# A change to a kernel

A Trainium2 kernel in raw Bass. Each change is traced through the code before it is run; then its result is given, and at the end why.

## The inputs

From the reference program:

~~~python
kernel_name = 'mk_decoder_preln_d2_seqx_r8_0bd736'
~~~

The reference program's inputs, by name, type and shape:

~~~text
x: float32 [16, 256, 128]
ctx_512: float32 [16, 64, 64]
L0_attn_in_proj_w: float32 [512, 128]
L0_attn_conv_w: float32 [256, 1, 4]
L0_attn_conv_b: float32 [256]
L0_attn_x_proj_w: float32 [40, 256]
L0_attn_dt_proj_w: float32 [256, 8]
L0_attn_dt_proj_b: float32 [256]
L0_attn_A_log: float32 [256, 16]
L0_attn_D: float32 [256]
L0_attn_out_proj_w: float32 [128, 256]
L0_attn_gate_w: float32 [8, 128]
L0_attn_w1: float32 [8, 512, 128]
L0_attn_w2: float32 [8, 128, 512]
L0_xattn_Wk: float32 [128, 128]
L0_xattn_bk: float32 [128]
L0_xattn_Wq: float32 [128, 128]
L0_xattn_bq: float32 [128]
L0_xattn_Wv: float32 [128, 128]
L0_xattn_bv: float32 [128]
L0_xattn_Wck: float32 [64, 128]
L0_xattn_bck: float32 [128]
L0_xattn_Wcq: float32 [128, 128]
L0_xattn_bcq: float32 [128]
L0_xattn_Wcv: float32 [64, 128]
L0_xattn_bcv: float32 [128]
L0_xattn_Wp: float32 [128, 128]
L0_xattn_bp: float32 [128]
L0_ffn_clip_x: float32 [1]
L0_ffn_clip_down: float32 [1]
L0_ffn_w_gate: float32 [352, 128]
L0_ffn_w_up: float32 [352, 128]
L0_ffn_w_down: float32 [128, 352]
L1_attn_w_in: float32 [128, 128]
L1_attn_w_out: float32 [128, 128]
L1_attn_w_gate: float32 [128, 128]
L1_attn_b_gate: float32 [128]
L1_attn_log_decay: float32 [64]
L1_attn_frequency: float32 [64]
L1_attn_coupling: float32 [4, 16, 16]
L1_attn_w_mlp1: float32 [512, 128]
L1_attn_b_mlp1: float32 [512]
L1_attn_w_mlp2: float32 [128, 512]
L1_attn_b_mlp2: float32 [128]
L1_attn_ln1_g: float32 [128]
L1_attn_ln1_b: float32 [128]
L1_attn_ln2_g: float32 [128]
L1_attn_ln2_b: float32 [128]
L1_xattn_ln1_g: float32 [128]
L1_xattn_ln1_b: float32 [128]
L1_xattn_ln2_g: float32 [128]
L1_xattn_ln2_b: float32 [128]
L1_xattn_a1_wq: float32 [16, 128, 32]
L1_xattn_a1_wk: float32 [16, 128, 32]
L1_xattn_a1_wv: float32 [16, 128, 32]
L1_xattn_a1_li1_w: float32 [512, 128]
L1_xattn_a1_li1_b: float32 [128]
L1_xattn_a1_lnx_g: float32 [128]
L1_xattn_a1_lnx_b: float32 [128]
L1_xattn_a1_lny_g: float32 [128]
L1_xattn_a1_lny_b: float32 [128]
L1_xattn_a1_ln3_g: float32 [128]
L1_xattn_a1_ln3_b: float32 [128]
L1_xattn_a1_li2_w: float32 [128, 512]
L1_xattn_a1_li2_b: float32 [512]
L1_xattn_a1_li3_w: float32 [512, 128]
L1_xattn_a1_li3_b: float32 [128]
L1_xattn_a2_wq: float32 [16, 128, 32]
L1_xattn_a2_wk: float32 [16, 64, 32]
L1_xattn_a2_wv: float32 [16, 64, 32]
L1_xattn_a2_li1_w: float32 [512, 128]
L1_xattn_a2_li1_b: float32 [128]
L1_xattn_a2_lnx_g: float32 [128]
L1_xattn_a2_lnx_b: float32 [128]
L1_xattn_a2_lny_g: float32 [64]
L1_xattn_a2_lny_b: float32 [64]
L1_xattn_a2_ln3_g: float32 [128]
L1_xattn_a2_ln3_b: float32 [128]
L1_xattn_a2_li2_w: float32 [128, 512]
L1_xattn_a2_li2_b: float32 [512]
L1_xattn_a2_li3_w: float32 [512, 128]
L1_xattn_a2_li3_b: float32 [128]
L1_ffn_Wr: float32 [8, 128]
L1_ffn_W1: float32 [8, 512, 128]
L1_ffn_W2: float32 [8, 128, 256]
~~~

## The kernel

This version passes the check below. Parts that the changes do not touch are left out, as marked.

~~~python
import itertools
import math
from contextlib import ExitStack
import concourse.bass as bass
from concourse import mybir
F32 = mybir.dt.float32
BF16 = mybir.dt.bfloat16
I32 = mybir.dt.int32
U32 = mybir.dt.uint32
ACT = mybir.ActivationFunctionType
ALU = mybir.AluOpType
AX_X = mybir.AxisListType.X
P = 128
NB, L = 16, 256
NT = NB * L // P
TB = L // P
C = 128
EPS = 1e-5
HOLES, BLANKS, SPILL = 17, 16, 2048
def wait(eng, sem, value):
    if isinstance(value, int) and value <= 0:
        return
    eng.wait_ge(sem, value)
# ... lines 24 to 71 left out
    def sb(self, name, shape, dt=F32):
        return self.ctx.enter_context(self.nc.sbuf_tensor(self.prefix + name, shape, dt))
# ... lines 74 to 78 left out
def load_all(sp, sem, pairs):
    for dst, src in pairs:
        sp.dma_start(dst, src).then_inc(sem, 16)
    return 16 * len(pairs)
class Norm:
# ... lines 84 to 100 left out
    def rows(self, nc, ve, st, turn, src, dst):
        self.stats(nc, ve, st, turn, src)
        self.scaled(nc, ve, st, turn, src, dst)
# ... lines 104 to 124 left out
def layout1(i, np):
    w1 = i["L0_attn_w1"].reshape(8, 4, P, C)
# ... lines 127 to 147 left out
def mamba(nc, xres, x2, ident, dram):
# ... lines 149 to 152 left out
    with ExitStack() as ctx:
        sc = Scope(nc, ctx, "s1_")
# ... lines 155 to 209 left out
        S = {n: sc.sem(n) for n in names}
        block = ctx.enter_context(nc.Block())
        def rows(buf, t):
            return buf[:, TB * t:TB * t + TB, :] if isinstance(t, int) else buf[:, bass.ds(t * TB, TB), :]
# ... lines 214 to 234 left out
        def _(pool):
            pool.memset(sel[:], 0.0).then_inc(S["zeroed"], 1)
            pool.memset(xnT[:, 0:TAPS - 1], 0.0).then_inc(S["zeroed"], 1)
            for c in range(2):
                pool.memset(decay[c][:, :, 0:1], 0.0).then_inc(S["zeroed"], 1)
            pool.wait_ge(S["zeroed"], 4)
# ... lines 241 to 246 left out
            st = Steps(pool, S["pool_step"])
# ... lines 248 to 297 left out
        def _(ac):
# ... lines 299 to 346 left out
            def soft(t):
# ... lines 348 to 358 left out
                nc.scalar.activation(part[:], em[:], ACT.Copy, bias=1.0).then_inc(S["kept_part"], 1)
                ac.wait_ge(S["kept_part"], 2 * t + 1)
                nc.scalar.activation(part[:], part[:], ACT.Copy, bias=-1.0).then_inc(S["kept_part"], 1)
            def logarithm(t):
                wait(ac, S["delta_ready"], t)
                nc.scalar.activation(lg[:], em[:], ACT.Ln, bias=1.0).then_inc(S["lg_ready"], 1)
            def decays(t, c, lo, hi):
                if c == 0:
                    ac.wait_ge(S["delta_ready"], t + 1)
                    if isinstance(t, int) and t == 0:
                        ac.wait_ge(S["setup"], 2)
                        ac.wait_ge(S["zeroed"], 4)
# ... lines 371 to 508 left out
        def _(ve):
            ve.wait_ge(S["setup"], 1)
            nc.vector.tensor_scalar(aneg[:], aneg[:], -1.0, None, ALU.mult).then_inc(S["setup"], 1)
            st = Steps(ve, S["step"])
# ... lines 513 to 529 left out
            def grow(t):
                ve.wait_ge(S["h_ready"], t + 1)
                nc.vector.tensor_tensor(rows(xres, t), rows(xres, t), h[:], ALU.add).then_inc(S["grown"], 1)
# ... lines 533 to 604 left out
def mlp(nc, xres, ident, dram, tag, src, dst):
    G = 4
    N = NT // G
    W = G * P
    H = 4
    with ExitStack() as ctx:
        sc = Scope(nc, ctx, tag)
        w1 = sc.sb("w1", [P, H, P])
# ... lines 613 to 625 left out
        S = {n: sc.sem(n) for n in names}
# ... lines 627 to 630 left out
        def rows(buf, t):
            return buf[:, G * t:G * t + G, :] if isinstance(t, int) else buf[:, bass.ds(t * G, G), :]
# ... lines 633 to 651 left out
        def _(ac):
# ... lines 653 to 659 left out
            ac.wait_ge(S["loaded"], 48)
            for t, s in groups(ac):
# ... lines 662 to 664 left out
                for c in range(H):
                    ac.wait_ge(S["hidden"], t * H + c + 1)
                    nc.scalar.activation(act[s][:, c, :], hidP[c][:], ACT.Gelu, bias=b1[:, c:c + 1]).then_inc(S["acted"], 1)
        @block.tensor
        def _(pe):
# ... lines 670 to 676 left out
            def hid(t, s):
                pe.wait_ge(S["xT_ready"], t + 1)
                for c in range(H):
                    wait(pe, S["acted"], (t - 1) * H + c + 1)
                    nc.tensor.matmul(hidP[c][:], w1[:, c, :], xT[s][:], start=True, stop=True).then_inc(S["hidden"], 1)
# ... lines 682 to 690 left out
            pe.wait_ge(S["loaded"], 48)
# ... lines 692 to 699 left out
        def _(ve):
            st = Steps(ve, S["step"])
# ... lines 702 to 710 left out
            def take(t, s):
                ve.wait_ge(S["out"], t + 1)
                st.sync()
                nc.vector.tensor_tensor(rows(dst, t), rows(dst, t), outP[s][:], ALU.add).then_inc(S["out_used"], 1)
# ... lines 715 to 717 left out
            ve.wait_ge(S["loaded"], 48)
# ... lines 719 to 728 left out
class Prepare:
    def __init__(self, nc, sc, src, hat, dst, affine, twice, add_to):
        self.nc, self.src, self.hat, self.dst, self.affine, self.twice, self.add_to = nc, src, hat, dst, affine, twice, add_to
# ... lines 732 to 736 left out
    def loads(self):
# ... lines 738 to 741 left out
    def rows(self, buf, b):
        return buf[:, TB * b:TB * b + TB, :] if isinstance(b, int) else buf[:, bass.ds(b * TB, TB), :]
# ... lines 744 to 746 left out
    def step(self, ve, st, b, k):
# ... lines 748 to 766 left out
def attend_self(nc, ident, dram, tag, hat, base, dst, kind, D, ln, bias, src, affine=None, twice=False):
    PAIRS, QUADS = 8, 4
    WIDE = D == 32
    SCALE = 1.0 / math.sqrt(D)
    OC = 16 * D
    OT = OC // P
# ... lines 773 to 778 left out
    with ExitStack() as ctx:
        sc = Scope(nc, ctx, tag)
        wq = sc.sb("wq", [P, 4, P])
# ... lines 782 to 788 stand in the diff
        bv = sc.sb("bv", [P, 2])
        bvw = [sc.sb(f"bvw{i}", [P, P]) for i in range(2)]
# ... lines 791 to 807 left out
        oU = sc.sb("oU", [P, OT, L])
        oT = sc.sb("oT", [P, OT, L])
        scoreP = [sc.ps(f"scoreP{i}", [P, 2, 512]) for i in range(2)]
        probP = sc.ps("probP", [P, 2, 512])
        oP = sc.ps("oP", [P, 2, L])
# ... lines 813 to 819 stand in the diff
        made = {n: sc.sem("made_" + n) for n in items}
        used = {n: sc.sem("used_" + n) for n in items}
        prep = Prepare(nc, sc, src, hat, base if affine else None, affine, twice, None)
        block = ctx.enter_context(nc.Block())
        def rows(buf, t):
            return buf[:, TB * t:TB * t + TB, :] if isinstance(t, int) else buf[:, bass.ds(t * TB, TB), :]
# ... lines 826 to 833 left out
        def cap(x):
            return min(x, NB) if isinstance(x, int) else x
        def earlier(t, s, p, d):
            if p >= d:
                return t, s, p - d
            return None if first(t) else (t - 1, 1 - s, p - d + PAIRS)
# ... lines 840 to 846 stand in the diff
            AT_B = {}
        def at(table, t, s, p, doing):
            for n, d in table.get(p, []):
                if (d < 0 and first(t)) or (d > 0 and last(t)):
# ... lines 851 to 857 stand in the diff
            loads += [(lnw[:], dram[tag + "ln"])]
        loads += prep.loads()
        LOADED = 16 * len(loads)
        @block.sync
        def _(sp):
            load_all(sp, S["loaded"], loads)
        @block.gpsimd
        def _(pool):
# ... lines 866 to 876 left out
            if not WIDE:
                for s in range(2):
                    pool.memset(v[s][:], 0.0).then_inc(S["zeroed"], 1)
            st = Steps(pool, S["pool_step"])
# ... lines 881 to 883 left out
            def stage_in(t, s):
                wait(pool, used["T"], t - 1)
                pool.wait_ge(prep.hat_ready, t + 1)
                st.hold(cell)
                nc.gpsimd.tensor_copy(hs[s][:], rows(hat, t)).then_inc(S["staged"], 1)
            def expand(t):
                pool.wait_ge(S["recip"], t + 1)
                wait(pool, made[RL], t)
# ... lines 892 to 912 left out
        def _(ac):
            ac.wait_ge(S["loaded"], LOADED)
            if kind == "causal":
                nc.scalar.activation(ident16[:], ident[:], ACT.Copy).then_inc(S["ident16_ready"], 1)
            if bias:
                nc.scalar.activation(bqs[:], bq[:], ACT.Copy, scale=SCALE).then_inc(S["bias_ready"], 1)
                for i in range(2):
                    nc.scalar.activation(bvw[i][:], ident[:], ACT.Identity, scale=0.0, bias=bv[:, i:i + 1]
                                         ).then_inc(S["values_spread"], 1)
                ac.wait_ge(S["bias_ready"], 1)
# ... lines 923 to 931 stand in the diff
                        nc.scalar.activation(xqT[:], itemP[:, 0:L], ACT.Identity, scale=lnw[:, 0:1], bias=lnw[:, 1:2])
                        ins = nc.scalar.activation(xkT[:], itemP[:, 0:L], ACT.Identity, scale=lnw[:, 2:3], bias=lnw[:, 3:4])
                    else:
                        ins = nc.scalar.activation(xqT[:], itemP[:, 0:L], ACT.Copy)
                elif n in ("Q0", "Q1"):
                    half = int(n[1])
                    wait(ac, S["scores"], (b - 1) * PAIRS + 4 + 4 * half)
                    i = 2 * half
                    if bias:
                        for c in range(2):
                            ins = nc.scalar.activation(q[:, i + c, :], itemP[:, c * L:c * L + L], ACT.Identity, scale=SCALE, bias=bqs[:, i + c:i + c + 1])
                    else:
                        ins = nc.scalar.activation(q[:, i:i + 2, :].rearrange("p c l -> p (c l)"), itemP[:], ACT.Copy, scale=SCALE)
                elif n in ("K0", "K1"):
                    half = int(n[1])
                    wait(ac, S["scores"], (b - 1) * PAIRS + 4 + 4 * half)
                    i = 2 * half
                    if bias:
                        for c in range(2):
                            ins = nc.scalar.activation(k[:, i + c, :], itemP[:, c * L:c * L + L], ACT.Identity, bias=bk[:, i + c:i + c + 1])
                    else:
                        ins = nc.scalar.activation(k[:, i:i + 2, :].rearrange("p c l -> p (c l)"), itemP[:], ACT.Copy)
                elif WIDE:
                    wait(ac, S["pv"], (b - 1) * QUADS)
                    ins = nc.scalar.activation(v[s][:, int(n[1]), :], itemP[:], ACT.Copy)
                else:
                    wait(ac, S["pv"], (b - 1) * QUADS)
                    for kt in range(TB):
                        spread = v[s][:, kt, :].rearrange("p (c x) -> p c x", x=P + D)[:, :, 0:P].rearrange("p c (j e) -> p c j e", e=32)[:, :, :, 0:D]
                        ins = nc.scalar.activation(spread, itemP[:, kt * P:kt * P + P].rearrange("p (c j d) -> p c j d", c=4, j=4), ACT.Copy)
                ins.then_inc(used[n], 1)
            def exps(t, s, p):
# ... lines 964 to 968 left out
                ac.wait_ge(S["maxed"], n + 1)
# ... lines 970 to 974 left out
            def o_take(t, c):
                if WIDE:
                    ac.wait_ge(S["pv"], t * QUADS + c + 1)
                    wait(ac, used["R0" if c < 2 else "R1"], t)
                    nc.scalar.activation(oU[:, c, :], oP[:, c % 2, :], ACT.Copy).then_inc(S["o_out"], 1)
                elif c == 3:
                    ac.wait_ge(S["pv"], t * QUADS + QUADS)
                    wait(ac, used["R0"], t)
                    nc.scalar.activation(oU[:, 0, :], oP[:, 0, :], ACT.Copy).then_inc(S["o_out"], 1)
            for n in ("T", "Q0", "K0"):
                take(n, 0, 0)
            for t, s in batches(ac):
                for p in range(PAIRS):
# ... lines 988 to 990 left out
                            o_take(e[0], e[2] // 2)
                    at(AT_A, t, s, p, take)
# ... lines 993 to 998 stand in the diff
            if kind == "causal":
                pe.wait_ge(S["ident16_ready"], 1)
# ... lines 1001 to 1010 stand in the diff
                              "T": [("L", b - 1), ("K1", b)], "Q0": [("T", b + 1)], "K0": [("Q0", b + 1)]}[n]
                for m, c in before:
                    wait(pe, used[m], c)
                if n == "T":
                    pe.wait_ge(S["staged"], b + 1)
                    for g in range(TB):
                        ins = nc.tensor.transpose(itemP[:, g * P:g * P + P], hs[s][:, g, :], ident[:])
                elif n in ("Q0", "Q1"):
                    for c in range(2):
                        ins = nc.tensor.matmul(itemP[:, c * L:c * L + L], wq[:, 2 * int(n[1]) + c, :], xqT[:], start=True, stop=True)
                elif n in ("K0", "K1"):
                    for c in range(2):
                        ins = nc.tensor.matmul(itemP[:, c * L:c * L + L], wk[:, 2 * int(n[1]) + c, :], xkT[:], start=True, stop=True)
                elif n in ("V0", "V1"):
                    for g in ([int(n[1])] if WIDE else range(TB)):
                        out = itemP[:, 0:OC] if WIDE else itemP[:, g * P:g * P + P]
                        ins = nc.tensor.matmul(out, xkT[:, g * P:g * P + P], wv[:], start=True, stop=True)
                elif n in ("R0", "R1"):
                    pe.wait_ge(S["expanded"], b + 1)
# ... lines 1030 to 1035 stand in the diff
                            ins = nc.tensor.matmul(itemP[:, g * P:g * P + P], oT[:, c, g * P:g * P + P], wo[:, c, :], start=(c == 0), stop=(c == OT - 1))
                ins.then_inc(made[n], 1)
            def scores(t, s, p):
                i = p % 2
                c = p // 2
                if p == 0:
                    pe.wait_ge(used["Q0"], t + 1)
                    pe.wait_ge(used["K0"], t + 1)
                if p == 4:
                    pe.wait_ge(used["Q1"], t + 1)
                    pe.wait_ge(used["K1"], t + 1)
# ... lines 1047 to 1061 left out
                ins.then_inc(S["scores"], 1)
# ... lines 1063 to 1070 left out
            def pv(t, s, quad):
                pe.wait_ge(S["probT_ready"], t * PAIRS + 2 * quad + 2)
                if quad == 0:
                    pe.wait_ge(used[VL], t + 1)
# ... lines 1075 to 1096 left out
            for n in ("T", "Q0", "K0"):
                if n != "T":
                    pe.wait_ge(used["T"], 1)
# ... lines 1100 to 1102 left out
            for t, s in batches(pe):
                for p in range(PAIRS):
                    scores(t, s, p)
                    at(AT_A, t, s, p, make)
# ... lines 1107 to 1109 left out
                    at(AT_B, t, s, p, make)
                    e = earlier(t, s, p, 2)
                    if e and e[2] % 2 == 1:
# ... lines 1113 to 1119 stand in the diff
            st = Steps(ve, S["step"])
            st.begin(0)
            if kind == "after":
                ve.wait_ge(S["masks"], 2)
            def maxes(t, s, p):
                i = p % 2
                n = t * PAIRS + p
                ve.wait_ge(S["scores"], n + 1)
# ... lines 1128 to 1134 left out
                ins.then_inc(S["maxed"], 1)
            def turn_out(t, s, p):
# ... lines 1137 to 1141 left out
                else:
                    nc.vector.tensor_tensor(probT[i][:], probP[:, :, 0:3 * P], mask[:].unsqueeze(1).to_broadcast([P, 2, 3 * P]),
                                            ALU.mult).then_inc(S["probT_ready"], 1)
            def recip(t, s):
                ve.wait_ge(S["exped"], t * PAIRS + PAIRS)
# ... lines 1147 to 1158 stand in the diff
                    return
                wait(ve, made["L"], b)
                half = int(n[1])
                ve.wait_ge(S["o_out"], b * 4 + 2 * half + 2 if WIDE else b + 1)
                w = 2 if WIDE else 1
                nc.vector.tensor_tensor(oT[:, w * half:w * half + w, :], oU[:, w * half:w * half + w, :],
                                        itemP[:, 0:w * L].rearrange("p (c l) -> p c l", c=w), ALU.mult).then_inc(used[n], 1)
            if affine:
                ve.wait_ge(S["loaded"], LOADED)
            for n in range(prep.norms + 1):
                prep.step(ve, st, 0, n)
            ve.wait_ge(S["loaded"], LOADED)
            if bias:
                ve.wait_ge(S["values_out"], 1)
                nc.vector.tensor_tensor(bo[:], bo[:], oP[:, 0, 0:C], ALU.add).then_inc(S["bo_ready"], 1)
                ve.wait_ge(S["bo_ready"], 1)
            for t, s in batches(ve):
                st.begin(t)
                for p in range(PAIRS):
# ... lines 1178 to 1183 left out
                    at(AT_A, t, s, p, take)
                    at(AT_B, t, s, p, take)
                    if p <= prep.norms and not last(t):
# ... lines 1187 to 1195 stand in the diff
    WIDE = D == 32
    SCALE = 1.0 / math.sqrt(D)
    OC = 16 * D
    OT = OC // P
# ... lines 1200 to 1202 left out
    with ExitStack() as ctx:
        sc = Scope(nc, ctx, tag)
        wq = sc.sb("wq", [P, OT, P])
# ... lines 1206 to 1212 stand in the diff
        lnw = sc.sb("lnw", [P, 4])
        sel = sc.sb("sel", [P, NSEL])
# ... lines 1215 to 1218 left out
        q = [sc.sb(f"q{s}", [P, OT, L]) for s in range(2)]
        kT = sc.sb("kT", [P, OT, KEYS])
# ... lines 1221 to 1229 left out
        oU = sc.sb("oU", [P, OT, L])
        oT = sc.sb("oT", [P, OT, L])
# ... lines 1232 to 1236 left out
        scoreP = [sc.ps(f"scoreP{i}", [P, 512]) for i in range(2)]
        probP = [sc.ps(f"probP{i}", [P, 2, L]) for i in range(2)]
# ... lines 1239 to 1248 stand in the diff
        made = {n: sc.sem("made_" + n) for n in items}
        used = {n: sc.sem("used_" + n) for n in items}
        prep = Prepare(nc, sc, base, hat, base, affine, False, add_to) if affine else None
        block = ctx.enter_context(nc.Block())
        def rows(buf, t):
            return buf[:, TB * t:TB * t + TB, :] if isinstance(t, int) else buf[:, bass.ds(t * TB, TB), :]
# ... lines 1255 to 1260 left out
        def cap(x):
            return min(x, NB) if known(x) else x
        def earlier(t, s, u, d):
# ... lines 1264 to 1270 stand in the diff
                    continue
                doing(n, t + d, (s + d) % 2)
        loads = [(wq[:], dram[tag + "wq"]), (wk[:], dram[tag + "wk"]), (wv[:], dram[tag + "wv"]), (wo[:], dram[tag + "wo"]),
                 (craw[:], dram["ctx"])]
# ... lines 1275 to 1281 stand in the diff
            loads += [(cln[:], dram[tag + "cln"])]
        if affine:
            loads += prep.loads()
        LOADED = 16 * len(loads)
        @block.sync
        def _(sp):
            load_all(sp, S["loaded"], loads)
        @block.gpsimd
        def _(pool):
            for s in range(2):
                pool.memset(v[s][:], 0.0).then_inc(S["zeroed"], 1)
            pool.memset(sel[:], 1.0).then_inc(S["sel_ready"], 1)
            pool.wait_ge(S["sel_ready"], 1)
            pool.affine_select(out=sel[:], in_=sel[:], compare_op=ALU.is_ge, fill=0.0, base=0,
                               pattern=[[-HROWS, NSEL]], channel_multiplier=1).then_inc(S["sel_ready"], 1)
            pool.wait_ge(S["sel_ready"], 2)
            pool.affine_select(out=sel[:], in_=sel[:], compare_op=ALU.is_ge, fill=0.0, base=HROWS - 1,
                               pattern=[[HROWS, NSEL]], channel_multiplier=-1).then_inc(S["sel_ready"], 1)
            pool.wait_ge(S["sel_ready"], 3)
            st = Steps(pool, S["pool_step"])
# ... lines 1302 to 1309 left out
            def stage_in(t, s):
                wait(pool, used["T"], t - 1)
                wait(pool, made["V"], t - 1)
# ... lines 1313 to 1315 left out
                nc.gpsimd.tensor_copy(hs[s][:], rows(hat, t)).then_inc(S["staged"], 1)
                src = yT[:, t * KEYS:t * KEYS + KEYS] if known(t) else yT[:, bass.ds(t * KEYS, KEYS)]
                nc.gpsimd.tensor_copy(y[s][:], src.unsqueeze(1).to_broadcast([KEYS, 2, KEYS])).then_inc(S["y_ready"], 1)
            def block_keys(t, s):
                pool.wait_ge(used["K"], t + 1)
                wait(pool, S["scores"], (t - 1) * U)
# ... lines 1322 to 1331 left out
            def expand(t):
                pool.wait_ge(S["recip"], t + 1)
                wait(pool, made[RL], t)
# ... lines 1335 to 1366 left out
        def _(ac):
            ac.wait_ge(S["loaded"], LOADED)
            if bias:
                nc.scalar.activation(bqs[:], bq[:], ACT.Copy, scale=SCALE).then_inc(S["bias_ready"], 1)
                ac.wait_ge(S["bias_ready"], 1)
            ac.wait_ge(S["zeroed"], 2)
            for i, half in enumerate((itemA, itemB)):
                ac.wait_ge(S["yT_mm"], i + 1)
                kw = dict(scale=cln[:, 0:1], bias=cln[:, 1:2]) if ctx_ln else {}
# ... lines 1376 to 1384 stand in the diff
                        ins = nc.scalar.activation(xqT[:], itemA[:, 0:L], ACT.Identity, scale=lnw[:, 0:1], bias=lnw[:, 1:2])
                    else:
                        ins = nc.scalar.activation(xqT[:], itemA[:, 0:L], ACT.Copy)
                elif n in ("Q0", "Q1"):
                    wait(ac, S["scores"], (b - 1) * U)
                    i = 2 * int(n[1])
                    if bias:
                        ins = nc.scalar.activation(q[s][:, 0, :], itemB[:, 0:L], ACT.Identity, scale=SCALE, bias=bqs[:, 0:1])
                    else:
                        ins = nc.scalar.activation(q[s][:, i:i + 2, :].rearrange("p c l -> p (c l)"), itemB[:], ACT.Copy, scale=SCALE)
                elif n == "K":
                    wait(ac, S["kbd_ready"], b)
                    if bias:
                        ins = nc.scalar.activation(kT[:, 0, :], itemB[:, 0:KEYS], ACT.Identity, bias=bk[:, 0:1])
                    else:
                        ins = nc.scalar.activation(kT[:].rearrange("p c k -> p (c k)"), itemB[:, 0:4 * KEYS], ACT.Copy)
                else:
                    wait(ac, S["pv"], (b - 1) * U)
                    for a in range(2):
                        rows_a = slice(64 * a, 64 * a + 64)
                        spread = v[s][rows_a, :].rearrange("p (c x) -> p c x", c=4)[:, :, 0:P].rearrange("p c (jp a e) -> p c jp a e", jp=2, a=2)
                        ins = nc.scalar.activation(spread[:, :, :, a, 0:D].rearrange("p c jp d -> p (c jp) d") if WIDE else spread[:, :, :, a, 0:D],
                                                   itemA[rows_a, 0:OC].rearrange("p (cj a d) -> p cj a d", a=2, d=D)[:, :, a, :] if WIDE else
                                                   itemA[rows_a, 0:OC].rearrange("p (c jp a d) -> p c jp a d", c=4, jp=2, a=2)[:, :, :, a, :],
                                                   ACT.Copy)
                ins.then_inc(used[n], 1)
# ... lines 1411 to 1422 left out
            def o_take(t, s, u):
                if WIDE:
                    ac.wait_ge(S["pv"], t * U + u + 1)
                    wait(ac, used["R0" if u < 2 else "R1"], t)
                    nc.scalar.activation(oU[:, u, :], oP[u % 2][:, 0:L], ACT.Copy).then_inc(S["o_out"], 1)
                elif u == 3:
                    ac.wait_ge(S["pv"], t * U + U)
                    wait(ac, used["R0"], t)
                    nc.scalar.activation(oU[:, 0, :], oP[s][:, 0:L], ACT.Copy).then_inc(S["o_out"], 1)
            for n in (("T", "K", "Q0", "V")):
                take(n, 0, 0)
            for t, s in batches(ac):
                for u in range(U):
# ... lines 1436 to 1438 left out
                    extras(t, s, u, take)
                    e = earlier(t, s, u, 1)
                    if e:
# ... lines 1442 to 1449 stand in the diff
            if ctx_ln:
                pe.wait_ge(S["chat_ready"], 1)
            for i, half in enumerate((itemA, itemB)):
                for j in range(4):
                    ins = nc.tensor.transpose(half[0:64, j * P:j * P + P], (chat if ctx_ln else craw)[:, 4 * i + j, :], ident[:])
# ... lines 1455 to 1462 stand in the diff
                    wait(pe, used[m], c)
                if n == "T":
                    pe.wait_ge(S["staged"], b + 1)
                    for g in range(TB):
                        ins = nc.tensor.transpose(itemA[:, g * P:g * P + P], hs[s][:, g, :], ident[:])
                elif n in ("Q0", "Q1"):
                    for i, c in enumerate((2 * int(n[1]), 2 * int(n[1]) + 1) if WIDE else (0,)):
                        ins = nc.tensor.matmul(itemB[:, i * L:i * L + L], wq[:, c, :], xqT[:], start=True, stop=True)
                elif n == "K":
                    pe.wait_ge(S["y_ready"], b + 1)
                    for c in range(OT):
                        ins = nc.tensor.matmul(itemB[:, c * KEYS:c * KEYS + KEYS], wk[:, c, :], y[s][:, 0, :], start=True, stop=True)
                elif n == "V":
                    pe.wait_ge(S["y_ready"], b + 1)
                    ins = nc.tensor.matmul(itemA[:, 0:OC], y[s][:].rearrange("p a k -> p (a k)"), wv[:], start=True, stop=True)
                elif n in ("R0", "R1"):
                    pe.wait_ge(S["expanded"], b + 1)
                    P_ = itemA if n == "R0" else itemB
# ... lines 1481 to 1486 stand in the diff
                            ins = nc.tensor.matmul(itemA[:, g * P:g * P + P], oT[:, c, g * P:g * P + P], wo[:, c, :], start=(c == 0), stop=(c == OT - 1))
                ins.then_inc(made[n], 1)
            def scores(t, s, u):
                i = u % 2
                if u == 0:
                    pe.wait_ge(used["Q0"], t + 1)
                    pe.wait_ge(S["kbd_ready"], t + 1)
                if WIDE and u == 2:
                    pe.wait_ge(used["Q1"], t + 1)
# ... lines 1496 to 1499 left out
                ins.then_inc(S["scores"], 1)
# ... lines 1501 to 1508 left out
            def pv(t, s, u):
                i = u % 2
                pe.wait_ge(S["probT_ready"], t * U + u + 1)
                if u == 0:
                    pe.wait_ge(used["V"], t + 1)
# ... lines 1514 to 1524 left out
            for t, s in batches(pe):
                for u in range(U):
                    scores(t, s, u)
                    extras(t, s, u, make)
# ... lines 1529 to 1532 left out
                    if e:
                        pv(*e)
# ... lines 1535 to 1542 stand in the diff
            st = Steps(ve, S["step"])
            st.begin(0)
            if ctx_ln:
                ve.wait_ge(S["loaded"], LOADED)
                cst = Steps(ve, S["cstep"])
                cst.begin(0)
                cnorm.rows(nc, ve, cst, 0, lambda g: craw[:, g, :], lambda g: chat[:, g, :])
# ... lines 1550 to 1554 left out
            def maxes(t, s, u):
                i = u % 2
                n = t * U + u
                ve.wait_ge(S["scores"], n + 1)
                wait(ve, S["subbed"], n - 1)
                nc.vector.tensor_reduce(nmax[:, i, :], groups(scoreP[i][:]), AX_X, ALU.max).then_inc(S["maxed"], 1)
                wait(ve, S["exped"], n - 1)
                ve.wait_ge(S["maxed"], n + 1)
# ... lines 1563 to 1570 left out
                                        AX_X, ALU.add).then_inc(S["densed"], 1)
            def recip(t, s):
                ve.wait_ge(S["densed"], t * U + U)
# ... lines 1574 to 1589 stand in the diff
                ve.wait_ge(S["o_out"], b * U + 2 * half + 2 if WIDE else b + 1)
                w = 2 if WIDE else 1
                P_ = itemA if n == "R0" else itemB
                nc.vector.tensor_tensor(oT[:, w * half:w * half + w, :], oU[:, w * half:w * half + w, :],
                                        P_[:, 0:w * L].rearrange("p (c l) -> p c l", c=w), ALU.mult).then_inc(used[n], 1)
            if affine:
                for b in range(2):
                    for n in range(prep.norms + 1):
                        prep.step(ve, st, b, n)
            for t, s in batches(ve):
                st.begin(t)
                for u in range(U):
# ... lines 1602 to 1606 left out
                            recip(t - 1, 1 - s)
                    extras(t, s, u, take)
                    if affine and u != 1 and not (known(t) and t + 2 >= NB):
# ... lines 1610 to 1619 stand in the diff
    return out.reshape(w.shape[0], 4, P)
def layout2(i, np):
    g = lambda n: i["L0_xattn_" + n]
    laid = {"ctx": i["ctx_512"].reshape(8, P, 64).transpose(1, 0, 2)}
    for tag, c in (("s2s_", ""), ("s2c_", "c")):
        laid.update({tag + "wq": heads32(g("W" + c + "q"), np), tag + "wk": heads32(g("W" + c + "k"), np), tag + "wv": g("W" + c + "v"),
                     tag + "wo": g("Wp").reshape(P, 1, C),
                     tag + "bq": heads32(g("b" + c + "q").reshape(1, P), np)[0].T, tag + "bk": heads32(g("b" + c + "k").reshape(1, P), np)[0].T})
# ... lines 1628 to 1641 left out
def stage3(nc, xres, ident, dram):
# ... lines 1643 to 1645 left out
    G = 4
# ... lines 1647 to 1650 left out
    with ExitStack() as ctx:
        sc = Scope(nc, ctx, "s3_")
# ... lines 1653 to 1690 left out
        S = {n: sc.sem(n) for n in names}
# ... lines 1692 to 1696 left out
        def rows(buf, t, n=G):
            return buf[:, n * t:n * t + n, :] if isinstance(t, int) else buf[:, bass.ds(t * n, n), :]
# ... lines 1699 to 1726 left out
        def _(ac):
            nc.scalar.activation(ident16[:], ident[:], ACT.Copy).then_inc(S["id16"], 1)
            ac.wait_ge(S["loaded"], 16 * LOADS)
# ... lines 1730 to 1787 left out
        def _(ve):
            st = Steps(ve, S["step"])
            st.begin(0)
            bc = lambda ap, shape: ap.to_broadcast(shape)
            ve.wait_ge(S["loaded"], 16 * LOADS)
# ... lines 1793 to 1827 left out
            for t, s in pairs(ve):
                wait(ve, S["turned"], t - 1)
                nc.vector.tensor_scalar(xqs[s], rows(xn, t), -ROUND, None, ALU.add).then_inc(S["xq_ready"], 1)
# ... lines 1831 to 1848 left out
            for t, s in pairs(ve):
# ... lines 1850 to 1863 left out
                nc.vector.tensor_tensor(y[:].rearrange("p (g c) -> p g c", g=G), outP[s].rearrange("p (g c) -> p g c", g=G),
                                        wdrow[:].unsqueeze(1).to_broadcast([P, G, C]), ALU.mult).then_inc(S["out_used"], 1)
# ... lines 1866 to 1874 left out
def stage4(nc, xres, ident, dram):
    K = 64
    G = 4
    N = NT // G
    W = G * P
    CH = W // K
    ALLCH = NT * P // K
    BCH = L // K
    H = 4
# ... lines 1884 to 1888 left out
    with ExitStack() as ctx:
        sc = Scope(nc, ctx, "s4_")
# ... lines 1891 to 1897 left out
        w1 = sc.sb("w1", [P, H, P])
# ... lines 1899 to 1939 left out
        S = {n: sc.sem(n) for n in names}
# ... lines 1941 to 1946 left out
        def rows(buf, t, n=G):
            return buf[:, n * t:n * t + n, :] if isinstance(t, int) else buf[:, bass.ds(t * n, n), :]
# ... lines 1949 to 1953 left out
        def _(sp):
# ... lines 1955 to 1958 left out
            sp.wait_ge(S["zeroed"], 2)
# ... lines 1960 to 1970 left out
        def _(pool):
            pool.memset(cpl[:], 0.0).then_inc(S["zeroed"], 1)
            pool.memset(table[:], 0.0).then_inc(S["zeroed"], 1)
# ... lines 1974 to 1986 left out
            nc.gpsimd.tensor_tensor(magp[:], magn[:].to_broadcast([K, K]), power[:], ALU.pow).then_inc(S["magp_ready"], 1)
# ... lines 1988 to 1990 left out
            def stage_in(t):
# ... lines 1992 to 1994 left out
                nc.gpsimd.tensor_copy(cs[:], part).then_inc(S["staged"], 1)
            st = Steps(pool, S["pool_step"])
# ... lines 1997 to 2007 left out
        def _(ac):
            ac.wait_ge(S["loaded"], 16 * (LOADS - 1))
# ... lines 2010 to 2014 left out
            for t, s in pairs(ac):
# ... lines 2016 to 2020 left out
                dst = beta[:, t * CH:t * CH + CH, :] if isinstance(t, int) else beta[:, bass.ds(t * CH, CH), :]
# ... lines 2022 to 2024 left out
                nc.scalar.activation(rows(gate, t), hP[:], ACT.Sigmoid).then_inc(S["gate_ready"], 1)
# ... lines 2026 to 2042 left out
            for t in turns(ac, N, last=1):
                for c in range(H):
# ... lines 2045 to 2047 left out
                    nc.scalar.activation(act[:, c, :], hidP[c % 2][:], ACT.Silu, bias=b1[:, c:c + 1]).then_inc(S["acted"], 1)
# ... lines 2049 to 2052 left out
        def _(pe):
            pe.wait_ge(S["loaded"], 16 * (LOADS - 1))
# ... lines 2055 to 2083 left out
            for i in range(8):
                wait(pe, S["states_out"], i - 1)
                dst = hidP[i % 2][:].rearrange("p (b n k) -> p b n k", n=BCH, k=8)
# ... lines 2087 to 2093 left out
            def front1(t):
                pe.wait_ge(S["staged"], t + 1)
# ... lines 2096 to 2114 left out
            for t in turns(pe, N, last=1):
                more = not (isinstance(t, int) and t == N - 1)
                pe.wait_ge(S["x2T_ready"], t + 1)
                for c in range(H):
                    wait(pe, S["acted"], t * H + c - 1)
                    nc.tensor.matmul(hidP[c % 2][:], w1[:, c, :], xT[0][:], start=True, stop=True).then_inc(S["hidden"], 1)
# ... lines 2121 to 2132 left out
        def _(ve):
            st = Steps(ve, S["step"])
            st.begin(0)
            ve.wait_ge(S["powers"], 1)
            ve.wait_ge(S["loaded"], 16 * (LOADS - 1))
# ... lines 2138 to 2149 left out
            ve.wait_ge(S["zeroed"], 2)
# ... lines 2151 to 2167 left out
            def front(t, s):
                ve.wait_ge(S["h_mm"], t + 1)
                rest.do(nc.vector.tensor_tensor(gh[:], hP[:], rows(gate, t), ALU.mult))
                nc.vector.tensor_tensor(x1[:], gh[:], rows(x0, t), ALU.add).then_inc(S["x1_ready"], 1)
# ... lines 2172 to 2180 left out
            for t in turns(ve, N, last=1):
# ... lines 2182 to 2185 left out
                nc.vector.tensor_tensor(rows(xres, t), rows(xres, t), outP[:], ALU.add).then_inc(S["out_used"], 1)
def layout5(i, np):
    g = lambda n: i["L1_xattn_" + n]
    laid = {"ctx": i["ctx_512"].reshape(8, P, 64).transpose(1, 0, 2)}
    for n in ("ln1_g", "ln1_b", "ln2_g", "ln2_b"):
        laid["s5" + n] = g(n).reshape(1, C)
    for tag, a in (("s5a_", "a1_"), ("s5c_", "a2_")):
        w = lambda n: g(a + n)
# ... lines 2194 to 2200 stand in the diff
    laid["s5a_ln"] = np.stack([w("lnx_g"), w("lnx_b"), w("lny_g"), w("lny_b")], axis=1)
    w3 = lambda a: np.stack([g(a + "ln3_g"), g(a + "ln3_b")], axis=1)
    laid["s5m_ln"], laid["s5n_ln"] = w3("a1_"), w3("a2_")
    for m, a in (("s5m_", "s5a_"), ("s5n_", "s5c_")):
        for n in ("w1", "b1", "w2", "b2"):
# ... lines 2206 to 2210 left out
def sparse(nc, xres, ident, dram, tag, glu, store, src=None):
    G = 4
# ... lines 2213 to 2221 left out
    B = 8
    xs, acc, filled = store
    with ExitStack() as ctx:
        sc = Scope(nc, ctx, tag)
        w1 = [sc.sb(f"w1{s}", [P, 4, P]) for s in range(B)]
# ... lines 2227 to 2232 left out
        before = sc.sb("before", [P, P])
# ... lines 2234 to 2277 left out
        S = {n: sc.sem(n) for n in names}
# ... lines 2279 to 2282 left out
        def rows(buf, t, g):
            i = t * G + g
            return buf[:, i, :] if isinstance(i, int) else buf[:, bass.ds(i, 1), :]
# ... lines 2286 to 2315 left out
        def _(pool):
# ... lines 2317 to 2330 left out
            pool.memset(before[:], 0.0).then_inc(S["consts"], 1)
# ... lines 2332 to 2355 left out
            st = Steps(ve, S["step"])
# ... lines 2357 to 2535 left out
        sc = Scope(nc, ctx, "s5_")
# ... lines 2537 to 2545 left out
def layout6(i, np):
    w1 = i["L1_ffn_W1"].reshape(8, 2, 2, P, C)
# ... lines 2548 to 2565 left out
        sc = Scope(nc, ctx, "")
        xres = sc.sb("xres", [P, NT, C])
        ident = sc.sb("ident", [P, P])
# ... lines 2569 to 2596 left out
def kernel(**inputs):
# ... lines 2598 to 2602 left out
    arrays, dram = {}, {}
    for name, a in laid.items():
        a = np.ascontiguousarray(a)
        arrays["in_" + name] = a
        dram[name] = nc.dram_tensor("in_" + name, a.shape, mybir.dt.from_np(a.dtype), kind="ExternalInput").ap()
# ... lines 2608 to 2611 left out
~~~

## The check

Each version is built for the chip and then run in the instruction-level simulator with its race detector on. The run must end, and the outputs must be finite and agree with the reference within bounds. A version can fail by a data race, a semaphore race, a deadlock, NaN or inf, wrong values, a read of memory that it has not written, or a refusal by the build. The simulator fills memory that was never written with NaN and refuses most reads of bytes that still belong to an earlier tile. The race detector takes semaphore waits and drains, with what follows from them, as order. Queue order serves between TensorE's matmuls and transposes, except in the row-tile case below; on another engine it does not order a compute instruction's write after an earlier compute instruction's read, whatever the distance. It also counts as data races, when nothing orders them, two engines on one PSUM bank and 32-partition quadrant, reads included; two matmuls from different row tiles of one tiling mode into one bank and quadrant; and two Pool instructions in which different Q7 cores both read or both write the same 16 partitions, the cores being counted from each operand's start partition. A wait on an engine's compute instruction covers its earlier compute instructions. Most reads of SBUF or PSUM bytes last written under another tensor's name are refused, padding included.

## Change 1, to the kernel above

~~~diff
--- before.py
+++ after.py
@@ -782,7 +782,8 @@
         wk = sc.sb("wk", [P, 4, P])
         wv = sc.sb("wv", [P, OC])
         wo = sc.sb("wo", [P, OT, C])
-        bo = sc.sb("bo", [P, C])
+        bo = sc.sb("bo", [P, 1] if WIDE else [P, C])
+        outT = sc.sb("outT", [P, L])
         bq = sc.sb("bq", [P, 4])
         bk = sc.sb("bk", [P, 4])
         bqs = sc.sb("bqs", [P, 4])
@@ -813,7 +814,7 @@
         itemP = sc.ps("itemP", [P, 512])
         names = ["loaded", "values_spread", "values_out", "bo_ready", "biased", "masks", "zeroed", "bias_ready", "ident16_ready", "step", "pool_step", "staged", "scores",
                  "maxed", "exped", "turned", "probT_ready", "pv", "o_out", "recip", "expanded"]
-        items = ["T", "Q0", "Q1", "K0", "K1", "V0", "V1", "R0", "R1", "L"] if WIDE else ["T", "Q0", "Q1", "K0", "K1", "V0", "R0", "L"]
+        items = ["T", "Q0", "Q1", "K0", "K1", "V0", "V1", "R0", "R1", "L", "M"] if WIDE else ["T", "Q0", "Q1", "K0", "K1", "V0", "R0", "L"]
         VL = "V1" if WIDE else "V0"
         RL = "R1" if WIDE else "R0"
         S = {n: sc.sem(n) for n in names}
@@ -840,7 +841,7 @@
         if WIDE:
             AT_A = {0: [("V0", 0)], 1: [("V1", 0)], 2: [("Q1", 0)], 3: [("K1", 0)], 4: [("L", -1)],
                     5: [("T", 1)], 6: [("Q0", 1)], 7: [("K0", 1)]}
-            AT_B = {1: [("R0", -1)], 2: [("R1", -1)]}
+            AT_B = {1: [("R0", -1)], 2: [("R1", -1)], 4: [("M", -1)]}
         else:
             AT_A = {0: [("V0", 0)], 1: [("Q1", 0)], 2: [("R0", -1)], 3: [("K1", 0)], 4: [("L", -1)],
                     5: [("T", 1)], 6: [("Q0", 1)], 7: [("K0", 1)]}
@@ -851,7 +852,7 @@
                     continue
                 doing(n, t + d, s if d == 0 else 1 - s)
         loads = [(wq[:], dram[tag + "wq"]), (wk[:], dram[tag + "wk"]), (wv[:], dram[tag + "wv"]), (wo[:], dram[tag + "wo"]),
-                 (bo[:], dram[tag + "bo"].to_broadcast([P, C]))]
+                 (bo[:], dram[tag + "bo"] if WIDE else dram[tag + "bo"].to_broadcast([P, C]))]
         if bias:
             loads += [(bq[:], dram[tag + "bq"]), (bk[:], dram[tag + "bk"]), (bv[:], dram[tag + "bv"])]
         if ln:
@@ -923,9 +924,13 @@
             if not WIDE:
                 ac.wait_ge(S["zeroed"], 2)
             def take(n, b, s):
-                if n in ("L", "R0", "R1"):
+                if n in ("R0", "R1", "M") or (n == "L" and not WIDE):
                     return
                 ac.wait_ge(made[n], b + 1)
+                if n == "L":
+                    wait(ac, made["M"], b)
+                    nc.scalar.activation(outT[:], itemP[:, 0:L], ACT.Identity, bias=bo[:, 0:1]).then_inc(used[n], 1)
+                    return
                 if n == "T":
                     wait(ac, made["K1"], b)
                     if ln:
@@ -993,6 +998,8 @@
                     exps(t, s, p)
             o_take(NB - 1, 2)
             o_take(NB - 1, 3)
+            if WIDE:
+                take("L", NB - 1, 1)
         @block.tensor
         def _(pe):
             pe.wait_ge(S["loaded"], LOADED)
@@ -1001,10 +1008,10 @@
                 pe.wait_ge(S["masks"], 2)
             def make(n, b, s):
                 if WIDE:
-                    before = {"V0": [("K0", b + 1)], "V1": [("V0", b + 1)], "R0": [("V1", cap(b + 2)), ("L", b)],
+                    before = {"V0": [("K0", b + 1)], "V1": [("V0", b + 1)], "R0": [("V1", cap(b + 2)), ("M", b)],
                               "Q1": [("R0", b), ("V1", b + 1)], "R1": [("Q1", cap(b + 2)), ("R0", b + 1)],
-                              "K1": [("R1", b), ("Q1", b + 1)], "L": [("K1", cap(b + 2)), ("R1", b + 1)],
-                              "T": [("L", b - 1), ("K1", b)], "Q0": [("T", b + 1)], "K0": [("Q0", b + 1)]}[n]
+                              "K1": [("R1", b), ("Q1", b + 1)], "L": [("K1", cap(b + 2)), ("R1", b + 1)], "M": [("L", b + 1)],
+                              "T": [("M", b - 1), ("K1", b)], "Q0": [("T", b + 1)], "K0": [("Q0", b + 1)]}[n]
                 else:
                     before = {"V0": [("K0", b + 1)], "Q1": [("V0", b + 1)], "R0": [("Q1", cap(b + 2)), ("L", b)],
                               "K1": [("R0", b), ("Q1", b + 1)], "L": [("K1", cap(b + 2)), ("R0", b + 1)],
@@ -1030,6 +1037,12 @@
                     for i, c in enumerate((2 * int(n[1]), 2 * int(n[1]) + 1) if WIDE else (0,)):
                         for r in range(TB):
                             ins = nc.tensor.transpose(itemP[:, i * L + r * P:i * L + r * P + P], rdx[:, r, c * P:c * P + P], ident[:])
+                elif n == "M":
+                    for g in range(TB):
+                        ins = nc.tensor.transpose(itemP[:, g * P:g * P + P], outT[:, g * P:g * P + P], ident[:])
+                elif WIDE:
+                    for c in range(OT):
+                        ins = nc.tensor.matmul(itemP[:, 0:L], wo[:, c, :], oT[:, c, :], start=(c == 0), stop=(c == OT - 1))
                 else:
                     for g in range(TB):
                         for c in range(OT):
@@ -1113,7 +1126,7 @@
                         pv(e[0], e[1], e[2] // 2)
             turn(NB - 1, 1, PAIRS - 1)
             pv(NB - 1, 1, QUADS - 1)
-            for n in (("R0", "R1", "L") if WIDE else ("R0", "L")):
+            for n in (("R0", "R1", "L", "M") if WIDE else ("R0", "L")):
                 make(n, NB - 1, 1)
         @block.vector
         def _(ve):
@@ -1147,12 +1160,14 @@
                 wait(ve, S["expanded"], t)
                 nc.vector.reciprocal(rden[:], den[s][:]).then_inc(S["recip"], 1)
             def take(n, b, s):
-                if n not in ("L", "R0", "R1"):
+                if n not in (("M", "R0", "R1") if WIDE else ("L", "R0")):
                     return
                 ve.wait_ge(made[n], b + 1)
-                if n == "L":
+                if n in ("L", "M"):
                     nc.vector.tensor_tensor(rows(dst, b), rows(base, b), itemP[:, 0:TB * P].rearrange("p (g c) -> p g c", g=TB),
-                                            ALU.add).then_inc(used["L"], 1)
+                                            ALU.add).then_inc(used[n], 1)
+                    if WIDE:
+                        return
                     ve.wait_ge(used["L"], b + 1)
                     nc.vector.tensor_tensor(rows(dst, b), rows(dst, b), bo[:].unsqueeze(1).to_broadcast([P, TB, C]), ALU.add
                                             ).then_inc(S["biased"], 1)
@@ -1187,9 +1202,9 @@
                         prep.step(ve, st, t + 1, p)
             turn_out(NB - 1, 1, PAIRS - 1)
             recip(NB - 1, 1)
-            for n in (("R0", "R1", "L") if WIDE else ("R0", "L")):
+            for n in (("R0", "R1", "M") if WIDE else ("R0", "L")):
                 take(n, NB - 1, 1)
-            ve.wait_ge(S["biased"], NB)
+            ve.wait_ge(used["M"] if WIDE else S["biased"], NB)
 def attend_cross(nc, ident, dram, tag, hat, base, dst, D, ln, bias, ctx_ln, affine=None, add_to=None):
     U = 4
     KEYS = 64
@@ -1206,7 +1221,8 @@
         wk = sc.sb("wk", [KEYS, OT, P])
         wv = sc.sb("wv", [KEYS, OC])
         wo = sc.sb("wo", [P, OT, C])
-        bo = sc.sb("bo", [P, C])
+        bo = sc.sb("bo", [P, 1])
+        outT = sc.sb("outT", [P, L])
         bq = sc.sb("bq", [P, 1])
         bk = sc.sb("bk", [P, 1])
         bqs = sc.sb("bqs", [P, 1])
@@ -1239,10 +1255,10 @@
         oP = [sc.ps(f"oP{i}", [P, 512]) for i in range(2)]
         itemA = sc.ps("itemA", [P, 512])
         itemB = sc.ps("itemB", [P, 512])
-        names = ["loaded", "biased", "sel_ready", "zeroed", "bias_ready", "cstep", "step", "pool_step", "staged", "scores", "maxed",
+        names = ["loaded", "sel_ready", "zeroed", "bias_ready", "cstep", "step", "pool_step", "staged", "scores", "maxed",
                  "subbed", "exped", "turned", "probT_ready", "pv", "densed", "o_out", "recip", "expanded", "yT_mm", "yT_ready",
                  "chat_ready", "y_ready", "kbd_ready"]
-        items = ["T", "Q0", "Q1", "K", "V", "R0", "R1", "L"] if WIDE else ["T", "Q0", "K", "V", "R0", "L"]
+        items = ["T", "Q0", "Q1", "K", "V", "R0", "R1", "L", "M"] if WIDE else ["T", "Q0", "K", "V", "R0", "L"]
         QL = "Q1" if WIDE else "Q0"
         RL = "R1" if WIDE else "R0"
         S = {n: sc.sem(n) for n in names}
@@ -1264,7 +1280,7 @@
             if u >= d:
                 return t, s, u - d
             return None if known(t) and t == 0 else (t - 1, 1 - s, u - d + U)
-        AT = {0: [("L", -2), ("Q1", 0)], 1: [("T", 1), ("K", 1)], 2: [("R0", -1), ("Q0", 1)], 3: [("V", 1), ("R1", -1)]}
+        AT = {0: [("L", -2), ("Q1", 0)], 1: [("M", -2), ("T", 1), ("K", 1)], 2: [("R0", -1), ("Q0", 1)], 3: [("V", 1), ("R1", -1)]}
         def extras(t, s, u, doing):
             for n, d in AT[u]:
                 if n not in items or (known(t) and not 0 <= t + d < NB):
@@ -1275,7 +1291,7 @@
         if bias:
             loads += [(bq[:], dram[tag + "bq"]), (bk[:], dram[tag + "bk"])]
         else:
-            loads += [(bo[:], dram[tag + "bo"].to_broadcast([P, C]))]
+            loads += [(bo[:], dram[tag + "bo"])]
         if ln:
             loads += [(lnw[:], dram[tag + "ln"])]
         if ctx_ln:
@@ -1376,9 +1392,13 @@
                 nc.scalar.activation(yT[:, 512 * i:512 * i + 512], half[0:64, :], ACT.Identity, **kw
                                      ).then_inc(S["yT_ready"], 1)
             def take(n, b, s):
-                if n in ("L", "R0", "R1"):
+                if n in ("R0", "R1", "M") or (n == "L" and not WIDE):
                     return
                 ac.wait_ge(made[n], b + 1)
+                if n == "L":
+                    wait(ac, made["M"], b)
+                    nc.scalar.activation(outT[:], itemA[:, 0:L], ACT.Identity, bias=bo[:, 0:1]).then_inc(used[n], 1)
+                    return
                 if n == "T":
                     wait(ac, made[QL], b)
                     if ln:
@@ -1442,8 +1462,12 @@
                         turn_out(*e)
                     exps(t, s, u)
             turn_out(NB - 1, 1, 3)
+            if WIDE:
+                take("L", NB - 2, 0)
             for u in range(1, 4):
                 o_take(NB - 1, 1, u)
+            if WIDE:
+                take("L", NB - 1, 1)
         @block.tensor
         def _(pe):
             pe.wait_ge(S["loaded"], LOADED)
@@ -1455,8 +1479,8 @@
                 ins.then_inc(S["yT_mm"], 1)
             pe.wait_ge(S["yT_ready"], 2)
             def make(n, b, s):
-                before = {"L": [("V", cap(b + 3)), ("R0", b + 1), (RL, b + 1)], "T": [("L", b - 2), ("V", b)],
-                          "R0": [("T", cap(b + 3)), ("L", b)], "V": [("R0", b - 1), ("T", b + 1)],
+                before = {"L": [("V", cap(b + 3)), ("R0", b + 1), (RL, b + 1)], "M": [("L", b + 1)], "T": [("M" if WIDE else "L", b - 2), ("V", b)],
+                          "R0": [("T", cap(b + 3)), ("M" if WIDE else "L", b)], "V": [("R0", b - 1), ("T", b + 1)],
                           "Q1": [("R1", b - 1), ("Q0", b + 1)], "K": [(QL, b)], "Q0": [("K", b + 1), ("T", b + 1)],
                           "R1": [("Q0", cap(b + 3)), ("Q1", cap(b + 2)), ("R1", b)]}[n]
                 for m, c in before:
@@ -1481,6 +1505,12 @@
                     for i, c in enumerate((2 * int(n[1]), 2 * int(n[1]) + 1) if WIDE else (0,)):
                         for r in range(TB):
                             ins = nc.tensor.transpose(P_[:, i * L + r * P:i * L + r * P + P], rdx[:, r, c * P:c * P + P], ident[:])
+                elif n == "M":
+                    for g in range(TB):
+                        ins = nc.tensor.transpose(itemA[:, g * P:g * P + P], outT[:, g * P:g * P + P], ident[:])
+                elif WIDE:
+                    for c in range(OT):
+                        ins = nc.tensor.matmul(itemA[:, 0:L], wo[:, c, :], oT[:, c, :], start=(c == 0), stop=(c == OT - 1))
                 else:
                     for g in range(TB):
                         for c in range(OT):
@@ -1535,8 +1565,9 @@
             turn(NB - 1, 1, 3)
             pv(NB - 1, 1, 2)
             pv(NB - 1, 1, 3)
-            make("L", NB - 2, 0)
-            for n in (("R0", "R1", "L") if WIDE else ("R0", "L")):
+            for n in (("L", "M") if WIDE else ("L",)):
+                make(n, NB - 2, 0)
+            for n in (("R0", "R1", "L", "M") if WIDE else ("R0", "L")):
                 make(n, NB - 1, 1)
         @block.vector
         def _(ve):
@@ -1574,16 +1605,12 @@
                 wait(ve, S["expanded"], t)
                 nc.vector.reciprocal(rden[:], den[s][:]).then_inc(S["recip"], 1)
             def take(n, b, s):
-                if n not in ("L", "R0", "R1"):
+                if n not in (("M", "R0", "R1") if WIDE else ("L", "R0")):
                     return
                 ve.wait_ge(made[n], b + 1)
-                if n == "L":
+                if n in ("L", "M"):
                     nc.vector.tensor_tensor(rows(dst, b), rows(base, b), itemA[:, 0:TB * P].rearrange("p (g c) -> p g c", g=TB),
-                                            ALU.add).then_inc(used["L"], 1)
-                    if not bias:
-                        ve.wait_ge(used["L"], b + 1)
-                        nc.vector.tensor_tensor(rows(dst, b), rows(dst, b), bo[:].unsqueeze(1).to_broadcast([P, TB, C]), ALU.add
-                                                ).then_inc(S["biased"], 1)
+                                            ALU.add).then_inc(used[n], 1)
                     return
                 wait(ve, made["L"], b)
                 half = int(n[1])
@@ -1610,10 +1637,10 @@
                         prep.step(ve, st, t + 2, (0, None, 1, 2)[u])
             sums(NB - 1, 1, 3)
             recip(NB - 1, 1)
-            take("L", NB - 2, 0)
-            for n in (("R0", "R1", "L") if WIDE else ("R0", "L")):
+            take("M" if WIDE else "L", NB - 2, 0)
+            for n in (("R0", "R1", "M") if WIDE else ("R0", "L")):
                 take(n, NB - 1, 1)
-            wait(ve, S["biased"], 0 if bias else NB)
+            ve.wait_ge(used["M" if WIDE else "L"], NB)
 def heads32(w, np):
     out = np.zeros((w.shape[0], 16, 32), w.dtype)
     out[:, :, 0:8] = w.reshape(w.shape[0], 16, 8)
@@ -2194,7 +2221,7 @@
         heads = lambda n: w(n).transpose(1, 0, 2)
         laid.update({tag + "wq": heads("wq").reshape(C, 4, P), tag + "wk": heads("wk").reshape(-1, 4, P),
                      tag + "wv": heads("wv").reshape(-1, 512), tag + "wo": w("li1_w").reshape(4, P, C).transpose(1, 0, 2),
-                     tag + "bo": w("li1_b").reshape(1, C), tag + "w1": w("li2_w").reshape(C, 4, P),
+                     tag + "bo": w("li1_b").reshape(C, 1), tag + "w1": w("li2_w").reshape(C, 4, P),
                      tag + "b1": w("li2_b").reshape(4, P).T, tag + "w2": w("li3_w").reshape(4, P, C).transpose(1, 0, 2),
                      tag + "b2": w("li3_b").reshape(1, C)})
     w = lambda n: g("a1_" + n)
~~~

### Trace

1. The diff, hunk by hunk.
 - `attend_self`: `bo` becomes [P,1] when WIDE; new SBUF `outT` [P,L].
 - Item "M" is added to WIDE `items` (`made["M"]`, `used["M"]`).
 - `AT_B` gains `4: [("M", -1)]`; the `bo` load follows its shape.
 - Scalar `take` handles "L" when WIDE (`itemP` to `outT`, plus bias), with a new tail call for batch 15.
 - `before`: R0 and T now wait on M; M waits on L.
 - PE: L becomes `wo`-stationary into `itemP[:, 0:L]`; M transposes `outT` back into `itemP`. The tail adds M.
 - Vector `take` handles M in place of L; the second bias add goes for WIDE; the final wait changes.
 - `attend_cross`: the same on `itemA`; `biased` is dropped; `AT[1]` gains `("M", -2)`; scalar, PE and vector tails are changed.
 - `layout5`: `bo` is reshaped to (C,1).

2. Algebra of the new L. `matmul(itemP[:, 0:L], wo[:, c, :], oT[:, c, :])` gives wo.T @ oT, which is [C,256], accumulated over c = 0..3 from `start=(c == 0)`. The Trainium skill says a matmul computes lhsT.T @ rhs. Channels are now on partitions, so `bias=bo[:, 0:1]` is per channel. M's two 128-wide transposes restore [token, channel] in the layout that vector reads as "p (g c)". 256 fp32 columns fit in one 2 KiB bank. The values are right.

3. Shapes of `bo`. s5a_ and s5c_ have 512-wide `wv`, so OC = 512 and WIDE holds; (C,1) matches [P,1]. The non-WIDE self path keeps [P,C] and the broadcast. In cross, `bo` is loaded only without `bias`, and a WIDE take reads it after `LOADED`. The vector bias fold `bo[:] + oP` in self needs [P,C]; the biased layout, s2, uses P-wide `wv`, hence non-WIDE. These close.

4. Self, `itemP` order at a middle trip t=5. PE makes V0(5), V1(5), R0(4), Q1(5), R1(4), K1(5), L(4), M(4), T(6), Q0(6), K0(6). L(4) waits used K1 ≥ 6 and used R1 ≥ 5. Scalar takes L(4) after made L ≥ 5 and made M ≥ 4, so M(3) has finished reading `outT`. M(4) waits used L ≥ 5. T(6) waits used M ≥ 5, which vector gives on M(4). Does vector overwrite `oT` early? R0 waits made L ≥ b, which covers L(b-1). No gap.

5. Self, cycle check at p=4. Scalar calls `take("L")` before exps for p=4. PE's L needs K1 (scalar, p=3) and R1 (vector, p=2). M comes after the turn of an earlier pair, whose exps are already past on scalar. First trip: d=-1 is skipped. Tail: PE makes R0, R1, L, M for 15. Scalar does `o_take(15,2)`, `o_take(15,3)` and then L(15); these o_takes come before L, so R1's need of `o_out` is met. Vector does R0, R1, M and waits used M ≥ 16. The self path runs to its end.

6. Vector's removed waits in self. `wait_ge(used["L"], b+1)` ordered the second add after the first; that add is gone. Later vector work still sees made M, which follows used R1, so vector instructions up to R1(b) remain covered.

7. Cross, `itemA` at t=5: L(3), M(3), T(6), R0(4), V(6). L(3): used V ≥ 6, R0 ≥ 4, R1 ≥ 4. M(3): used L ≥ 4. T(6): used M ≥ 4, given by M(3). R0(4): used T ≥ 7 and used M ≥ 4. V(6): used R0 ≥ 5. Bank handovers are ordered. Scalar takes L(3) at u=0; PE issues L(3) after scores(5,0) and M(3) after scores(5,1); nothing there waits on scalar work placed after its take. At t=0 and t=1 the L(-2), M(-2) items are skipped.

8. Cross, the tail. PE prints
 `turn(NB - 1, 1, 3)`, `pv(NB - 1, 1, 2)`, `pv(NB - 1, 1, 3)`, and only then `make(n, NB - 2, 0)` for L and M.
 Scalar prints `turn_out(NB - 1, 1, 3)`, `take("L", NB - 2, 0)`, and only then `for u in range(1, 4): o_take(NB - 1, 1, u)`.
 Take L(14) begins with `ac.wait_ge(made["L"], 15)`. Increment 15 of made L is the L(14) that PE issues after pv(15,3). Can pv(15,3) run before `o_take(15,1)`?

9. Buffers of pv. `oP` has two banks, `i = u % 2` in pv, and the WIDE `o_take` reads `oP[u % 2][:, 0:L]`. So pv(15,1) and pv(15,3) share `oP[1]`, and pv(15,3) must not write before scalar has copied pv(15,1) out. That copy is `o_take(15,1)`, the first of the tail loop; only u=0 of batch 15 has been taken inside the loop. The wait in pv is among the left-out lines, but the passing version needs PE held on `o_out` ≥ 15*4+2 = 62 there, or it would have raced on `oP[1]`.

10. Values at that point. `o_out` stands at 61 (60 from batches 0..14, plus o_take(15,0)). Scalar waits made L ≥ 15; made L stands at 14, since in the loop t=15 produced L(13). PE stands in pv(15,3) needing `o_out` 62. The increment to 62 is behind scalar's wait, and the increment to 15 is behind PE's wait. Can another engine break it? `o_out` is incremented only in scalar's `o_take`, made L only by PE. Vector merely waits, at M(14). The cycle is closed on every schedule. In the version before, scalar had no L to take, so o_take(15,1) ran at once and released pv(15,3).

11. Remaining places: SBUF grows by 1 KiB for `outT`, less what `bo` gives back; the total cannot be formed. Two semaphores per WIDE stage are added. The new operands (scalar reading PSUM and writing fp32 SBUF, PE reading SBUF) are legal.

12. Weighing. The math, the steady handovers and the self tail hold. The WIDE cross tail places L(14) on scalar ahead of o_take(15,1), while PE places it behind pv(15,3), which needs that o_take. This is certain on every schedule. If pv lacked the `o_out` wait it would instead be a race, but the earlier version's passing speaks against that. The forecast is a hang at the end of the wide cross attention.

Verdict before the run: it deadlocks (chance of passing: 4 in 100).

### Result

The version deadlocked.

~~~text
DeadlockException: Deadlock detected!
simulate(): machine quiescent with 14 timeline(s) still parked — deadlock:
  Core 0: ACT waits for PE, PE waits for ACT.
  The program has branches, so an instruction said to be still to come may never run.
  Core 0: ACT is stuck at I-15498 (EventSemaphore, just before kernel.py:1400): s5c_made_L (Sem139) is 14 and must be >= 15. PE I-16152 (Matmult, kernel.py:1513) would add 1, but comes 6 instructions after I-16144, where PE is stuck; 1 more instruction would add to it.
  Core 0: PE is stuck at I-16144 (Matmult, kernel.py:1550): s5c_o_out (Sem124) is 61 and must be >= 62. ACT I-15502 (Activation, kernel.py:1447) would add 1, but comes 3 instructions after I-15498, where ACT is stuck; 2 more instructions would add to it.
  Core 0: PL is stuck at I-16867 (EventSemaphore, just before kernel.py:70): barrier_Pool_Activation_PE_DVE_SP_gather (Sem96) is 1 and must be >= 4. SP I-16877 (Drain, just before kernel.py:81) would add 1, but comes 1 instruction after I-16865, where SP is stuck; 30 more instructions would add to it.
  Core 0: SP is stuck at I-16865 (EventSemaphore, just after kernel.py:81): barrier_Pool_Activation_PE_DVE_SP_release (Sem97) is 0 and must be >= 1. PL I-16868 (EventSemaphore, just before kernel.py:70) would add 4, but c
~~~

## Trying a fix

Steps 8 to 10 found this: ACT at s5c_made_L 14 of 15 is `take("L", NB - 2, 0)`; PE at s5c_o_out 61 of 62 is `pv(15,3)`. Scalar must run the three `o_take` calls first, matching PE's tail order.

~~~diff
--- before.py
+++ after.py
@@ -1463,9 +1463,8 @@
                     exps(t, s, u)
             turn_out(NB - 1, 1, 3)
-            if WIDE:
-                take("L", NB - 2, 0)
             for u in range(1, 4):
                 o_take(NB - 1, 1, u)
             if WIDE:
+                take("L", NB - 2, 0)
                 take("L", NB - 1, 1)
         @block.tensor
~~~

The three `o_take` calls need only pv(15,1..3) and used R0 and R1 at 15, which vector gives inside its loop. They release pv(15,3), then L(14), scalar's take, M(14), R0(15), R1(15), L(15) and M(15) follow. `outT` stays guarded by made M ≥ 15. No buffer or count changes. The remaining risk is a fault in later stages or in the values, which the deadlock hid; it weighs little. Chance of passing: 90 in 100.

The patched version passed the check.

The run confirms that the reordered scalar tail ends the deadlock and that the whole kernel passes; the patched version was not run on a chip. The patch cures the fault and gives up nothing of the change. "Scalar must run the three `o_take` calls first" is too strong: only the one at u = 1 has to precede the take. PE's tail, where L(14) and M(14) could go ahead of pv(15,3), is another place to mend by this reading; that version was not run. Naming pv(15,3) rests on left-out lines.

## Why change 1 failed

The deciding rule, from the code and the message: each engine takes its waits in program order, so two engines that each wait for an increment queued behind the other's wait never move. Before the change vector took L, which left scalar's tail free to release PE. A chip would hang too (not run): the Trainium skill lists an unsatisfiable set of semaphore waits as a cause of hangs.

The trace in hindsight. The forecast was right. Steps 8 and 10 decided it and hold: the first set the two tails side by side, the second closed the cycle with the message's values. Step 9 rested on left-out lines: pv's wait on `o_out` was inferred from the reuse of `oP[u % 2]`, and the message's required value agrees with it. The count of 61 in step 10 also rested on the left-out `o_take` call inside the loop, supported by the tail's `range(1, 4)`. Step 7's "nothing there waits on scalar work placed after its take" leaned on unseen parts of pv and scores; the patched version, which keeps the steady loop, passed with it. The same pass supports the self tail of step 5 and the algebra of step 2.

To carry over. When an item's consumer moves to another engine, compare the order of the loop's tail on producer and consumer: a new wait placed ahead of that engine's remaining releases deadlocks if the producer needs one of those releases first.
